# A change to a kernel

A Trainium2 kernel in raw Bass. Each change is traced through the code before it is run; then its result is given, and at the end why.

## The inputs

From the reference program:

~~~python
kernel_name = 'mk_seq_preln_d1_jaxref_r4_1ec1fd'
~~~

The reference program's inputs, by name, type and shape:

~~~text
L0_attn_u: float32 [2, 4096, 256]
L0_attn_W_in: float32 [4640, 256]
L0_attn_conv_w: float32 [4352, 4]
L0_attn_conv_b: float32 [4352]
L0_attn_z_bias: float32 [256]
L0_attn_D: float32 [32]
L0_attn_W_out: float32 [256, 256]
L0_ffn_weight: float32 [256, 256]
L0_ffn_bias: float32 [256]
L0_ffn_delta_w: float32 [256, 8]
L0_ffn_delta_act: float32 [1]
~~~

## The kernel

This version passes the check below. Parts that the changes do not touch are left out, as marked.

~~~python
from contextlib import ExitStack
import concourse.bass as bass
from concourse import mybir
ALU = mybir.AluOpType
ACT = mybir.ActivationFunctionType
F32, F16, BF16, I32 = mybir.dt.float32, mybir.dt.float16, mybir.dt.bfloat16, mybir.dt.int32
AX = mybir.AxisListType
P = 128
D = 256
KT = D // P
NH = 32
HD = D // NH
# ... lines 13 to 16 left out
NSUB = T // P
# ... lines 18 to 37 left out
class Steps:
    def __init__(self, sem, names, lead=0):
        self.sem, self.names, self.lead = sem, names.split(), lead
    def after(self, name, turn):
        return (turn + self.lead) * len(self.names) + self.names.index(name) + 1
    def turns(self, n):
        return (n + self.lead) * len(self.names)
class Dmas:
    def __init__(self, sem):
        self.sem = sem
    def done(self, n):
        return n * 16 + 16
def build(nc, u, w_in, conv_w, conv_b, z_bias, d_skip, w_out, f_w, f_b, f_dw, f_da, constf, constb, out):
    NB, L, _ = u.shape
    BPB = L // T
    NBLK = NB * BPB
    NG = NBLK * NP
    u_v = u.rearrange("b (n s p) d -> (b n) p s d", p=P, s=NSUB)
    out_v = out.rearrange("b (n h s p) d -> (b n) h p s d", p=P, s=NSUB // 2, h=2)
    with ExitStack() as ctx:
        def sb(name, shape, dt=F32):
            return ctx.enter_context(nc.sbuf_tensor(name, shape, dt))
        def sem(name):
            return ctx.enter_context(nc.semaphore(name))
        cs_d = nc.dram_tensor("cs_d", [NBLK, NH, 3, T], BF16).ap()
        ecs_d = nc.dram_tensor("ecs_d", [NBLK, NH, T], F32).ap()
        yd_d = nc.dram_tensor("yd_d", [NBLK, D, T], F32).ap()
        yo_d = nc.dram_tensor("yo_d", [NBLK, NP, P, P], F32).ap()
# ... lines 66 to 107 left out
        XRB = sb("XRB", [P, 2, 2 * D])
# ... lines 109 to 121 left out
        XR = [XRB[:, 0, :], XRB[:, 1, :]]
# ... lines 123 to 141 left out
        psN3 = psN.rearrange("n (a c) -> n a c", c=CS)
        psGb = psG.bitcast(BF16)[:, 0:512]
        ld_const, ld_fb, ld_rc = sem("ld_const"), sem("ld_fb"), sem("ld_rc")
        ld_w, ld_cw = [sem("ld_w0"), sem("ld_w1")], sem("ld_cw")
        ld_u, ld_uc, ld_y = sem("ld_u"), sem("ld_uc"), sem("ld_y")
        ld_rows = [sem("ld_rows0"), sem("ld_rows1")]
        st_cs, st_out = Dmas(sem("st_cs")), Dmas(sem("st_out"))
        st_y = [Dmas(sem("st_y0")), Dmas(sem("st_y1"))]
        ROW_DMAS, Y_DMAS, CS_DMAS, YST_DMAS = 2, 12, 5, 2
        zeroed = sem("zeroed")
        w_dve = Steps(sem("w_dve"), "max floor expo scale undo par")
        w_act = Steps(sem("w_act"), "scaled")
        t_pe = Steps(sem("t_pe"), "t")
        t_act = Steps(sem("t_act"), "high", lead=2)
        t_dve = Steps(sem("t_dve"), "low", lead=2)
        o_dve = Steps(sem("o_dve"), "wout amax floor expo inv step inv2 xs clip bits clamp up q wq wq2 wq3 "
                                    "p1 r1 p2 r2 p3")
        r_dve = Steps(sem("r_dve"), "b1 s1 b2 s2 b3")
        o_act = Steps(sem("o_act"), "tanh down up")
        o_pe = Steps(sem("o_pe"), "wout wq")
        l_dve = Steps(sem("l_dve"), "stats aggr eps norm0 norm1")
        l_pool = Steps(sem("l_pool"), "rstd")
        a_pe = Steps(sem("a_pe"), "ut0 ut1 a wdt d0 xt z0 z1")
        a_act = Steps(sem("a_act"), "uh0 uh1 abs e ln wd ecs wdt d0 xd z0 z1 ez lz sig", lead=1)
        a_dve = Steps(sem("a_dve"), "ul0 ul1 halo relu dt cs tail p1 r1 p2 r2 p3 dm", lead=1)
        a_pool = Steps(sem("a_pool"), "xw0 xw gz", lead=1)
        h_pe = Steps(sem("h_pe"), "xt d0", lead=1)
        h_act = Steps(sem("h_act"), "xd d0", lead=1)
        h_pool = Steps(sem("h_pool"), "xw0 xw xs", lead=1)
        f_pe = Steps(sem("f_pe"), "b c", lead=3)
        f_act = Steps(sem("f_act"), "b3 b2 c3 c2", lead=3)
        f_dve = Steps(sem("f_dve"), "b0 b1 c0 c1", lead=3)
        f_pool = Steps(sem("f_pool"), "b c", lead=3)
        b_pe = Steps(sem("b_pe"), "t s n d", lead=2)
        b_act = Steps(sem("b_act"), "btk lm", lead=2)
        b_dve = Steps(sem("b_dve"), "carry scan", lead=2)
# ... lines 178 to 186 stand in the diff
        blk = ctx.enter_context(nc.Block())
        N_CONST = 8 + 2 * NSUB + 3
        N_RC = 8
        def at(i):
            return bass.ds(i, 1)
        def conv_turn(b, v, last):
            return b * (NP + 1) + (v if v < 14 or last and v < 10 else v - 1) - (1 if last and v > 10 else 0)
        def first_block(b):
            return isinstance(b, int) and b == 0
        def pair_turn(b, j, last=False):
            return conv_turn(b, FRONT.index(j), last)
        def run_blocks(engine, body):
            body(0, 0, c=False, tail=False)
            body(1, 1, tail=False)
            if UNROLLED:
                for b in range(2, NBLK - 2):
                    body(b, b % 2)
            else:
                with engine.Fori(0, (NBLK - 4) // 2) as k:
                    for p in range(2):
                        body(k * 2 + 2 + p, p)
            body(NBLK - 2, 0, ln=False)
            body(NBLK - 1, 1, a=False, ln=False)
        @blk.sync
        def _(sync):
            for dmas in (st_out, st_cs, *st_y):
                sync.sem_inc(dmas.sem, dmas.done(0))
            def load_u(b):
                sync.wait_ge(a_pe.sem, a_pe.after("ut1", b - 1))
                sync.dma_start(LNU[:, :, :], u_v[b]).then_inc(ld_u, 16)
            def load_weights(c):
                if c >= 2:
# ... lines 219 to 254 left out
            def load_rows(b, j, g):
                e = j % 2
                if j == 0:
                    sync.wait_ge(st_cs.sem, st_cs.done((b + 1) * CS_DMAS))
# ... lines 259 to 264 left out
            def store_y(b, j, g):
# ... lines 266 to 268 left out
                sync.dma_start(yd_d[b][rows].rearrange("r (c l) -> c r l", l=Q), YSB[e][:, 0:Q]
                               ).then_inc(st_y[e].sem, 16)
                sync.dma_start(yo_d[b][j], YSB[e][:, Q:3 * Q]).then_inc(st_y[e].sem, 16)
            def store_sums(b):
                sync.wait_ge(a_dve.sem, a_dve.after("p3", b))
                for s in range(NSUB):
                    sync.dma_start(cs_d[b][:, :, s * P:(s + 1) * P], CSP[s * NH:(s + 1) * NH, :, :]
                                   ).then_inc(st_cs.sem, 16)
                sync.wait_ge(a_act.sem, a_act.after("ecs", b))
                sync.dma_start(ecs_d[b].rearrange("h (s t) -> s h t", s=NSUB), AB[:, 6, :]).then_inc(st_cs.sem, 16)
            def load_c(b):
                for e in range(2):
                    sync.wait_ge(st_y[e].sem, st_y[e].done((b + 1) * (NP // 2 * YST_DMAS)))
# ... lines 282 to 285 left out
                for half in range(2):
                    cols = slice(half * HT, (half + 1) * HT)
                    for ct in range(2):
                        pairs = yo_d[b].rearrange("j (s r) t -> s j r t", s=NSUB)[:, ct * (NP // 2):(ct + 1) * (NP // 2)]
                        for s in range(2):
                            sync.dma_start(YO[half][:, ct, s * P:(s + 1) * P],
                                           pairs[half * 2 + s, :, 0:16, :]).then_inc(ld_y, 16)
                    sync.dma_start(YD[half], yd_d[b].rearrange("(c p) t -> p c t", p=P)[:, :, cols]).then_inc(ld_y, 16)
                sync.wait_ge(c_dve.sem, c_dve.after("res1", b - 1))
                sync.dma_start(UC, u_v[b]).then_inc(ld_uc, 16)
            def store_c(b, half):
                sync.wait_ge(c_dve.sem, c_dve.after(f"out{half}", b))
                sync.dma_start(out_v[b][half], XR[half].rearrange("p (s d) -> p s d", s=2)).then_inc(st_out.sem, 16)
            def body(b, p, a=True, c=True, tail=True, ln=True):
                g0 = b * NP
                for v in range(SLOTS):
                    if v >= 2 and FRONT[v - 2] not in ("X", "Z"):
                        store_y(b, FRONT[v - 2], g0 + FRONT[v - 2])
                    if v < 2 and c:
                        store_y(b - 1, NP - 2 + v, g0 - 2 + v)
                    if FRONT[v] not in ("X", "Z") and not (FRONT[v] == NP - 1 and not a):
                        j = FRONT[v] + 1
                        load_rows(b if j < NP else b + 1, j % NP, g0 + j)
                    if v == 2 and c:
# ... lines 310 to 321 stand in the diff
            sync.dma_start(IDB[:, :], constb[:, 0:P]).then_inc(ld_const, 16)
            sync.dma_start(ONESB[:, :], constb[0:3, 640:768]).then_inc(ld_const, 16)
            sync.dma_start(FDA[:, :], f_da.rearrange("(a b) -> a b", a=1).broadcast_to([P, 1])).then_inc(ld_const, 16)
# ... lines 325 to 350 left out
            for i in range(3):
                sync.dma_start(FBP[i:i + 1, :], FBS[:, i, :]).then_inc(ld_fb, 16)
            run_blocks(sync, body)
# ... lines 354 to 359 stand in the diff
            sync.wait_ge(st_out.sem, st_out.done(NBLK * 2))
        def split(ap, q=QB):
            return ap.rearrange("p (n q) -> p n q", q=q)
        def halves(ap):
            return ap.rearrange("p (h t) -> p h t", h=2)
        def tap(tile, k):
            return tile[:, :, k + 1:k + 1 + HT]
        @blk.vector
        def _(dve):
# ... lines 369 to 374 left out
            for steps in (t_dve, a_dve, b_dve, m_dve, c_dve):
# ... lines 376 to 393 left out
            def l_norm(b, half):
                dve.wait_ge(l_pool.sem, l_pool.after("rstd", b))
                for s in (half * 2, half * 2 + 1):
# ... lines 397 to 447 left out
            def scan(b, j, g):
                if j == 0:
                    dve.wait_ge(a_act.sem, a_act.after("d0", b))
                if j == NP // 2:
                    dve.wait_ge(h_act.sem, h_act.after("d0", b))
# ... lines 453 to 463 left out
            def a_low(b, p, i):
# ... lines 465 to 467 left out
                v_.scalar_tensor_tensor(UT[p][:, :, 1, cols], split(psG, HT), U_SCALE, UT[p][:, :, 0, cols],
                                        ALU.mult, ALU.subtract).then_inc(a_dve.sem, 1)
            def a_halo(b, p):
                v_.tensor_scalar(UT[p][:, :, :, 0:HALO], UT[1 - p][:, :, :, T:T + HALO], keep[:, at(b * NP)], None,
                                 ALU.mult).then_inc(a_dve.sem, 1)
            def a_then(b):
                def then(ins, name):
                    ins.then_inc(a_dve.sem, 1)
                    dve.wait_ge(a_dve.sem, a_dve.after(name, b))
                return then
            def a_relu(b):
                dve.wait_ge(a_act.sem, a_act.after("abs", b))
                v_.tensor_scalar(AB[:, 0, :], psG[:, 0:P], UNDO[:, 4:5], 0.0, ALU.mult, ALU.max).then_inc(a_dve.sem, 1)
            def a_sums(b):
                then = a_then(b)
                dve.wait_ge(a_act.sem, a_act.after("ln", b))
                dve.wait_ge(a_dve.sem, a_dve.after("relu", b))
# ... lines 485 to 487 left out
                v_.tensor_tensor(split(AB[:, 7, :], Q), cs[:, :, Q - 1:Q].broadcast_to([P, 2, Q]), cs, ALU.subtract
                                 ).then_inc(a_dve.sem, 1)
            def a_parts(b):
                then = a_then(b)
                dve.wait_ge(st_cs.sem, st_cs.done(b * CS_DMAS))
# ... lines 493 to 496 left out
                v_.tensor_copy(CSP[:, 2, :], AB[:, 4, :]).then_inc(a_dve.sem, 1)
            def a_chunks(b):
                dve.wait_ge(a_act.sem, a_act.after("ecs", b))
                dve.wait_ge(h_pe.sem, h_pe.after("d0", b - 1))
                ends = split(AB[:, 6, :], Q)[:, :, Q - 1].unsqueeze(1).broadcast_to([P, NP * NSUB, 2])
                v_.tensor_tensor(DM[:, :, :, :].rearrange("h j s c -> h (j s) c"), ends,
                                 MK4[:, :, :].rearrange("h j s -> h (j s)").unsqueeze(2).broadcast_to([P, NP * NSUB, 2]),
                                 ALU.mult).then_inc(a_dve.sem, 1)
            def c_then(b):
                def then(ins, name):
                    ins.then_inc(c_dve.sem, 1)
                    dve.wait_ge(c_dve.sem, c_dve.after(name, b))
                return then
            def c_res(b, i):
                dve.wait_ge(ld_uc, (b + 1) * 16)
                dve.wait_ge(st_out.sem, st_out.done(b * 2 - 1 + i) if i else st_out.done(b * 2 - 1))
                dve.wait_ge(c_pe.sem, c_pe.after(f"wot{i}", b))
                v_.tensor_tensor(XR[i], psG, UC[:, 2 * i:2 * i + 2, :].rearrange("p s d -> p (s d)"), ALU.add
                                 ).then_inc(c_dve.sem, 1)
            def c_stats(b, i):
                dve.wait_ge(c_dve.sem, c_dve.after(f"res{i}", b))
                for s in range(2):
                    k = v_.bn_stats(STC[:, i, s, :], XR[i][:, s * D:(s + 1) * D])
                k.then_inc(c_dve.sem, 1)
            def c_sums(b, i):
                dve.wait_ge(c_dve.sem, c_dve.after(f"stats{i}", b))
                for s in range(2):
                    k = v_.bn_aggr(MVC[:, i, s, :], STC[:, i, s, :])
                k.then_inc(c_dve.sem, 1)
                dve.wait_ge(c_dve.sem, c_dve.after(f"aggr{i}", b))
                v_.tensor_scalar(VEC[:, i, :], MVC[:, i, :, 1], EPS, None, ALU.add).then_inc(c_dve.sem, 1)
# ... lines 528 to 538 left out
            def round_bits(then, x):
                then(v_.tensor_scalar(QM[:, :].bitcast(I32), QX[:, :].bitcast(I32), EXPONENT, None, ALU.bitwise_and),
                     "bits" + x)
            def round_clamp(then, x):
                then(v_.tensor_scalar(QM[:, :], QM[:, :], 1.0, 4.0, ALU.max, ALU.min), "clamp" + x)
            def round_up(then, x):
                then(v_.scalar_tensor_tensor(QX[:, :], QM[:, :], MAGIC, QX[:, :], ALU.mult, ALU.add), "up" + x)
            def round_down(then, x):
                then(v_.scalar_tensor_tensor(QX[:, :], QM[:, :], -MAGIC, QX[:, :], ALU.mult, ALU.add), "q" + x)
            def c_norm(b, i):
                dve.wait_ge(c_pool.sem, c_pool.after(f"rstd{i}", b))
                for s in range(2):
                    cols = slice(s * D, (s + 1) * D)
                    k = v_.tensor_scalar(QX[:, cols], XR[i][:, cols], MVC[:, i, s, 0:1], RSTDC[:, i, s:s + 1],
                                         ALU.subtract, ALU.mult)
                k.then_inc(c_dve.sem, 1)
                dve.wait_ge(c_dve.sem, c_dve.after(f"norm{i}", b))
                exponents(c_then(b), str(i), QX[:, :])
            def c_scale(b, i):
                c_then(b)(v_.scalar_tensor_tensor(split(QX[:, :]), split(QX[:, :]), FS[:, 2, 2 * NQB:2 * NQB + 1],
                                                  q_inv.unsqueeze(2).broadcast_to([P, 2 * NQB, QB]),
                                                  ALU.mult, ALU.mult), f"xs{i}")
                clipped(c_then(b), str(i))
            def c_quantised(b, i):
                dve.wait_ge(c_dve.sem, c_dve.after(f"q{i}", b))
                if i:
                    dve.wait_ge(c_pe.sem, c_pe.after("xqt0", b))
                else:
                    dve.wait_ge(c_pe.sem, c_pe.after("xqt1", b - 1))
                v_.tensor_tensor(split(XQ[:, :]), split(QX[:, :]),
                                 q_step.unsqueeze(2).broadcast_to([P, 2 * NQB, QB]), ALU.mult).then_inc(c_dve.sem, 1)
            def c_out(b, i):
                dve.wait_ge(c_pe.sem, c_pe.after(f"ffn{i}", b))
                v_.tensor_tensor(XR[i], psG, XR[i], ALU.add).then_inc(c_dve.sem, 1)
# ... lines 573 to 584 left out
            def o_round():
                round_bits(o_then, "")
                round_clamp(o_then, "")
                round_up(o_then, "")
# ... lines 589 to 612 left out
            def body(b, p, a=True, c=True, tail=True, ln=True):
                g0 = b * NP
                for v in range(SLOTS):
# ... lines 616 to 619 left out
                    tv = conv_turn(b, v, not a)
# ... lines 621 to 624 left out
                        conv_first(tv, 0, front, BC[front % 2][:, 0, :])
                    if v == 0 and a:
# ... lines 627 to 652 stand in the diff
                        masked(gb)
                    if front == "X":
                        if a:
                            conv_first(tv, 1, W_X, XC[1 - p][:, 1, :])
# ... lines 657 to 701 stand in the diff
                        o_round()
                    if v == 16 and not c:
# ... lines 704 to 715 left out
            v_.memset(UT[0][:, :, :, 0:HALO], 0.0).then_inc(a_dve.sem, 1)
            w_scales(1, 8)
            a_relu(0)
# ... lines 719 to 739 left out
            bias_parts()
            carry(0, 0)
# ... lines 742 to 747 stand in the diff
            c_quantised(NBLK - 2, 1)
            c_out(NBLK - 2, 1)
            t = NBLK - 1
            c_res(t, 0)
            c_stats(t, 0)
            c_sums(t, 0)
# ... lines 754 to 770 stand in the diff
            c_quantised(t, 1)
            c_out(t, 1)
        @blk.gpsimd
        def _(pool):
# ... lines 775 to 779 left out
            pool.sem_inc(f_pool.sem, f_pool.turns(-1))
            pool.wait_ge(zeroed, 2)
            def add_taps(tv, tile, dst):
                name = "bc"[tile]
                pool.wait_ge(f_dve.sem, f_dve.after(name + "1", tv))
                g_.tensor_tensor(dst, dst, TAP[tile][:, :], ALU.add).then_inc(f_pool.sem, 1)
            def root(dst, src, steps):
                g_.tensor_tensor(dst, src, POW[:, 0:src.shape[1]], ALU.pow).then_inc(steps.sem, 1)
            def weighted(ct, half, p):
                rows = slice(half * Q, (half + 1) * Q)
# ... lines 790 to 792 left out
                return g_.tensor_tensor(w[:, :, heads, half:16:2], x[:, :, heads, half * 16:half * 16 + HD],
# ... lines 794 to 800 left out
            def a_weighted(b, p):
                if not first_block(b):
                    pool.wait_ge(b_pe.sem, b_pe.after("n", b * NP - NP // 2 - 1))
                pool.wait_ge(a_act.sem, a_act.after("xd", b))
                weigh_halves(a_pool, b, p, 0)
            def h_weighted(b, p):
                pool.wait_ge(b_pe.sem, b_pe.after("n", b * NP - 1))
                pool.wait_ge(h_act.sem, h_act.after("xd", b))
                weigh_halves(h_pool, b, p, 1)
            def h_skip(b, p, ct):
                if ct == 0:
                    pool.wait_ge(h_pe.sem, h_pe.after("xt", b))
# ... lines 813 to 821 left out
            def c_step(b, name, p, i):
                cols = slice(i * HT, (i + 1) * HT)
                if name == "yo":
                    pool.wait_ge(ld_y, (b + 1) * (Y_DMAS * 16))
                    ins = g_.tensor_tensor(YO[i], YO[i], ECS[:, :, cols], ALU.mult)
                elif name == "yd":
                    pool.wait_ge(c_pool.sem, c_pool.after(f"yo{i}", b))
                    ins = g_.tensor_tensor(YO[i], YO[i], YD[i], ALU.add)
                elif name == "yx":
                    pool.wait_ge(h_pool.sem, h_pool.after("xs", b))
                    pool.wait_ge(c_pool.sem, c_pool.after(f"yd{i}", b))
                    ins = g_.tensor_tensor(YO[i], YO[i], XC[p][:, :, cols], ALU.add)
                else:
                    pool.wait_ge(a_pool.sem, a_pool.after("gz", b))
                    pool.wait_ge(c_pool.sem, c_pool.after(f"yx{i}", b))
                    ins = g_.tensor_tensor(YO[i], YO[i], GZ[p][:, :, cols], ALU.mult)
                ins.then_inc(c_pool.sem, 1)
            def c_root(b, i):
                pool.wait_ge(c_dve.sem, c_dve.after(f"eps{i}", b))
# ... lines 841 to 844 left out
            def body(b, p, a=True, c=True, tail=True, ln=True):
                for v in range(SLOTS):
                    front = FRONT[v]
                    tv = conv_turn(b, v, not a)
# ... lines 849 to 851 left out
                    elif front != "Z":
                        add_taps(tv, 0, BC[front % 2][:, 0, :])
# ... lines 854 to 874 stand in the diff
                        if a:
# ... lines 876 to 889 stand in the diff
                        h_skip(b, p, 1)
                    if v == 16 and a:
# ... lines 892 to 896 left out
            pool.wait_ge(f_pool.sem, f_pool.after("c", -1))
# ... lines 898 to 902 left out
            for i in range(2):
                for name in ("yo", "yd", "yx", "gate"):
                    c_step(NBLK - 1, name, 1, i)
            for i in range(2):
                c_root(NBLK - 1, i)
        @blk.scalar
        def _(act):
# ... lines 910 to 917 left out
            for steps in (t_act, a_act, h_act, b_act, y_act, c_act):
# ... lines 919 to 942 left out
            def conv_next(tv, tile, pair):
# ... lines 944 to 946 left out
                act.wait_ge(f_pool.sem, f_pool.after(name, tv - 1))
# ... lines 948 to 956 left out
            def outputs(j, g, n):
                e = j % 2
                act.wait_ge(st_y[e].sem, st_y[e].done(n))
# ... lines 960 to 968 left out
            def a_logs(b):
                act.wait_ge(a_act.sem, a_act.after("abs", b))
# ... lines 971 to 973 left out
            def a_decays(b):
                act.wait_ge(a_dve.sem, a_dve.after("tail", b))
                a_.activation(AB[:, 8, :], AB[:, 7, :], ACT.Exp).then_inc(a_act.sem, 1)
                act.wait_ge(st_cs.sem, st_cs.done(b * CS_DMAS))
                a_.activation(AB[:, 6, :], AB[:, 5, :], ACT.Exp).then_inc(a_act.sem, 1)
            def a_weights(b, p):
                if not first_block(b):
                    act.wait_ge(h_pool.sem, h_pool.after("xw", b - 2))
                act.wait_ge(a_pe.sem, a_pe.after("wdt", b))
                a_.activation(WDT[p][:, :, :].rearrange("p s h -> p (s h)"), psG[:, 0:P], ACT.Copy
                              ).then_inc(a_act.sem, 1)
# ... lines 985 to 988 left out
            def token_rows(ct):
                heads = slice(ct * (NH // 2), (ct + 1) * (NH // 2))
                for half in range(2):
                    rows = slice(half * Q, (half + 1) * Q)
                    x = XD[rows, :, :].rearrange("p s (h w) -> p s h w", w=32)
                    i = a_.activation(x[:, :, heads, half * 16:half * 16 + HD],
                                      psG[rows, :].rearrange("p (s h q) -> p s h q", s=NSUB, q=HD), ACT.Copy)
                return i
            def a_rows(b):
                if not first_block(b):
                    act.wait_ge(b_dve.sem, b_dve.after("scan", b * NP - NP // 2 - 1))
                act.wait_ge(a_pe.sem, a_pe.after("d0", b))
                decay_rows(0).then_inc(a_act.sem, 1)
            def a_tokens(b):
                if not first_block(b):
# ... lines 1004 to 1007 left out
            def h_tokens(b):
                act.wait_ge(y_pe.sem, y_pe.after("y", b * NP - 1))
                act.wait_ge(h_pool.sem, h_pool.after("xw", b - 1))
                act.wait_ge(h_pe.sem, h_pe.after("xt", b))
                token_rows(1).then_inc(h_act.sem, 1)
            def h_rows(b):
                act.wait_ge(b_dve.sem, b_dve.after("scan", b * NP - 1))
                act.wait_ge(h_pe.sem, h_pe.after("d0", b))
                decay_rows(1).then_inc(h_act.sem, 1)
# ... lines 1017 to 1038 left out
            def body(b, p, a=True, c=True, tail=True, ln=True):
                g0 = b * NP
                for v in range(SLOTS):
# ... lines 1042 to 1048 left out
                    tv = conv_turn(b, v, not a)
# ... lines 1050 to 1069 left out
                    if v == 1 and a:
                        a_high(b + 1, 1 - p, 1)
                    if v == 2 and a:
# ... lines 1073 to 1087 stand in the diff
                    if v == 15 and a:
                        a_exp(b + 1, 1 - p)
                    if front == "X":
# ... lines 1091 to 1104 left out
                    if v == 6 and a:
                        a_weights(b + 1, 1 - p)
# ... lines 1107 to 1121 left out
            a_decays(0)
            for i in range(3, 7):
                w_high(i)
            a_weights(0, 0)
# ... lines 1126 to 1146 left out
            c_tokens(NBLK - 2, 1)
            c_tokens(NBLK - 1, 0)
            c_tokens(NBLK - 1, 1)
        @blk.tensor
        def _(pe):
# ... lines 1152 to 1154 left out
            for steps in (h_pe, b_pe, y_pe, c_pe):
# ... lines 1156 to 1176 left out
            def project(ps_tile, w, p):
                for half in range(2):
                    i = products(ps_tile[:, half, 0:HALO + HT], w, UT[p], slice(half * HT, half * HT + HALO + HT))
                return i
            def project_z(ps_tile, w, p):
                for half in range(2):
                    i = products(ps_tile[:, half, 0:HT], w, UT[p], slice(half * HT + HALO, half * HT + HALO + HT))
                return i
            def tokens(tv, e, g):
                pe.wait_ge(f_pool.sem, f_pool.after("b", tv))
# ... lines 1187 to 1204 left out
            def decays(e, h):
                pe.wait_ge(ld_rows[e], (h + 1) * (ROW_DMAS * 16))
                out_t = psT.rearrange("p (h s l) -> p s h l", h=2, l=Q)
                for sub in range(NSUB):
                    for half in range(2):
                        c8 = sub * 2 + half
                        i = mm(out_t[half * Q:(half + 1) * Q, sub], RS[e][:, c8, :],
                               RM[e][:, c8, :].rearrange("r (h l) -> r h l", h=2), start=True, stop=True)
                i.then_inc(b_pe.sem, 1)
            def scores(tv, e, g):
                pe.wait_ge(f_pool.sem, f_pool.after("c", tv))
                pe.wait_ge(y_act.sem, y_act.after("ysb", g - 1))
                for sub in range(NSUB):
                    for half in range(2):
                        for h in range(2):
                            t = sub * P + half * Q
                            i = mm(psS[half * Q:(half + 1) * Q, h, sub * Q:(sub + 1) * Q],
# ... lines 1222 to 1224 left out
            def outputs(b, j, g):
                e = j % 2
                if j == 0:
                    pe.wait_ge(a_act.sem, a_act.after("xd", b))
                if j == NP // 2:
                    pe.wait_ge(h_act.sem, h_act.after("xd", b))
                pe.wait_ge(y_act.sem, y_act.after("ysb", g - 1))
                pe.wait_ge(m_dve.sem, m_dve.after("m", g))
                for half in range(2):
                    for sub in range(NSUB):
                        t = sub * P + half * Q
                        mm(psY[sub * 32:sub * 32 + 16, Q + half * Q:2 * Q + half * Q], SCR[:, j, :, 2 * sub + half],
# ... lines 1237 to 1243 left out
            def u_transpose(b, i):
                pe.wait_ge(l_dve.sem, l_dve.after("norm1" if i else "norm0", b))
# ... lines 1246 to 1250 left out
            def a_project(b, p):
                pe.wait_ge(a_act.sem, a_act.after("uh1", b))
                pe.wait_ge(a_dve.sem, a_dve.after("ul1", b))
# ... lines 1254 to 1257 left out
            def a_weights(b):
                pe.wait_ge(a_act.sem, a_act.after("wd", b))
                transpose(psG[:, 0:P], AB[:, 8, :]).then_inc(a_pe.sem, 1)
# ... lines 1261 to 1264 left out
            def a_rows(b):
                pe.wait_ge(a_dve.sem, a_dve.after("dm", b))
                decay_ends(0, a_pe)
            def h_rows(b):
                decay_ends(1, h_pe)
            def x_transpose(p, ct, steps):
                for s in range(NSUB):
                    i = transpose(psG[:, s * P:(s + 1) * P], XC[p][:, ct, s * P:(s + 1) * P])
                i.then_inc(steps.sem, 1)
            def c_project(b, i):
                pe.wait_ge(c_pool.sem, c_pool.after(f"gate{i}", b))
# ... lines 1276 to 1280 left out
            def c_transpose(b, i):
                pe.wait_ge(c_dve.sem, c_dve.after(f"xq{i}", b))
                for k in range(2 * KT):
                    x = transpose(psGb[:, k * P:(k + 1) * P], XQ[:, k * P:(k + 1) * P], IDB[:, :])
                x.then_inc(c_pe.sem, 1)
            def c_linear(b, i):
                pe.wait_ge(c_act.sem, c_act.after(f"xqt{i}", b))
                for s in range(2):
                    dst = psG[:, s * D:(s + 1) * D]
                    mm(dst, ONESB[:, :], FBP[:, :], start=True, stop=False)
                    for k in range(KT):
                        for part in range(3):
                            x = mm(dst, XQT[:, s * KT + k, :], WQT[:, k, part, :], start=False,
                                   stop=k == KT - 1 and part == 2)
                x.then_inc(c_pe.sem, 1)
            def body(b, p, a=True, c=True, tail=True, ln=True):
                g0 = b * NP
                def first(v):
                    if v == 0 and a:
                        if tail:
                            pe.wait_ge(c_dve.sem, c_dve.after("out0", b - 2))
                        elif c:
                            pe.wait_ge(o_dve.sem, o_dve.after("p3", 0))
                        else:
                            pe.wait_ge(a_act.sem, a_act.after("xd", b))
                        u_transpose(b + 1, 0)
                    if v == 1 and a:
                        pe.wait_ge(a_act.sem, a_act.after("uh0", b + 1))
                        pe.wait_ge(a_dve.sem, a_dve.after("ul0", b + 1))
# ... lines 1310 to 1339 stand in the diff
                            for ct in range(2):
                                i = transpose(psG[:, ct * D + k * P:ct * D + (k + 1) * P],
# ... lines 1342 to 1376 stand in the diff
                        for ot in range(2):
                            for k in range(KT):
                                i = transpose(psG[:, k * D + ot * P:k * D + (ot + 1) * P],
                                              QX[:, ot * D + k * P:ot * D + (k + 1) * P])
                        i.then_inc(o_pe.sem, 1)
                for v in range(SLOTS):
# ... lines 1383 to 1389 left out
                    tv = conv_turn(b, v, not a)
# ... lines 1391 to 1394 left out
                    elif front == "X":
                        if a:
                            pe.wait_ge(f_dve.sem, f_dve.after("b1", tv - 1))
                            pe.wait_ge(a_dve.sem, a_dve.after("halo", b + 1))
                            project(psB, WALL[:, W_X, 0], 1 - p).then_inc(f_pe.sem, 1)
                    else:
                        pe.wait_ge(f_dve.sem, f_dve.after("b1", tv - 1))
                        if v == 0:
                            pe.wait_ge(a_dve.sem, a_dve.after("halo", b))
# ... lines 1404 to 1436 left out
            pe.wait_ge(a_dve.sem, a_dve.after("ul0", 0))
# ... lines 1438 to 1440 left out
            pe.wait_ge(a_dve.sem, a_dve.after("halo", 0))
# ... lines 1442 to 1445 left out
            pe.wait_ge(a_act.sem, a_act.after("abs", 0))
            pe.wait_ge(a_dve.sem, a_dve.after("relu", 0))
            a_weights(0)
            pe.wait_ge(a_act.sem, a_act.after("wdt", 0))
            a_rows(0)
            pe.wait_ge(a_act.sem, a_act.after("d0", 0))
            pe.wait_ge(f_pool.sem, f_pool.after("b", -1))
            x_transpose(0, 0, a_pe)
# ... lines 1454 to 1465 left out
            last = NBLK - 1
# ... lines 1467 to 1471 left out
            pe.wait_ge(c_dve.sem, c_dve.after("out0", last - 1))
            c_transpose(last - 1, 1)
            outputs(last, NP - 1, NG - 1)
            c_linear(last - 1, 1)
            pe.wait_ge(c_dve.sem, c_dve.after("out1", last - 1))
            c_project(last, 0)
            pe.wait_ge(c_dve.sem, c_dve.after("res0", last))
            c_project(last, 1)
            pe.wait_ge(c_dve.sem, c_dve.after("res1", last))
            c_transpose(last, 0)
            c_linear(last, 0)
            pe.wait_ge(c_dve.sem, c_dve.after("out0", last))
# ... lines 1484 to 1528 left out
~~~

## The check

Each version is built for the chip and then run in the instruction-level simulator with its race detector on. The run must end, and the outputs must be finite and agree with the reference within bounds. A version can fail by a data race, a semaphore race, a deadlock, NaN or inf, wrong values, a read of memory that it has not written, or a refusal by the build. The simulator fills memory that was never written with NaN and refuses most reads of bytes that still belong to an earlier tile. The race detector takes semaphore waits and drains, with what follows from them, as order. Queue order serves between TensorE's matmuls and transposes, except in the row-tile case below; on another engine it does not order a compute instruction's write after an earlier compute instruction's read, whatever the distance. It also counts as data races, when nothing orders them, two engines on one PSUM bank and 32-partition quadrant, reads included; two matmuls from different row tiles of one tiling mode into one bank and quadrant; and two Pool instructions in which different Q7 cores both read or both write the same 16 partitions, the cores being counted from each operand's start partition. A wait on an engine's compute instruction covers its earlier compute instructions. Most reads of SBUF or PSUM bytes last written under another tensor's name are refused, padding included.

## Change 1, to the kernel above

~~~diff
--- before.py
+++ after.py
@@ -178,9 +178,9 @@
         m_dve = Steps(sem("m_dve"), "m", lead=2)
         y_pe = Steps(sem("y_pe"), "y", lead=2)
         y_act = Steps(sem("y_act"), "ysb", lead=2)
-        c_dve = Steps(sem("c_dve"), "res0 stats0 aggr0 eps0 res1 norm0 amax0 floor0 expo0 inv0 step0 xs0 clip0 "
-                                    "bits0 clamp0 up0 q0 stats1 xq0 aggr1 eps1 norm1 amax1 floor1 expo1 inv1 step1 "
-                                    "xs1 clip1 bits1 out0 clamp1 up1 q1 xq1 out1", lead=1)
+        c_dve = Steps(sem("c_dve"), "res0 stats0 aggr0 eps0 res1 norm0 amax0 floor0 expo0 inv0 step0 xs0 clip0 stats1 "
+                                    "bits0 clamp0 up0 q0 xq0 aggr1 eps1 norm1 amax1 floor1 expo1 inv1 step1 "
+                                    "out0 xs1 clip1 bits1 clamp1 up1 q1 xq1 out1", lead=1)
         c_act = Steps(sem("c_act"), "xqt0 xqt1", lead=1)
         c_pe = Steps(sem("c_pe"), "wot0 wot1 xqt0 ffn0 xqt1 ffn1", lead=1)
         c_pool = Steps(sem("c_pool"), "yo0 yd0 yx0 gate0 yo1 yd1 yx1 gate1 rstd0 rstd1", lead=1)
@@ -310,12 +310,12 @@
                         load_c(b - 1)
                     if v == 2 and ln:
                         load_u(b + 2)
-                    if v == 5 and a:
+                    if v == 0 and tail:
+                        store_c(b - 2, 0)
+                    if v == 6 and a:
                         store_sums(b + 1)
-                    if v == 5 and tail:
+                    if v == 9 and tail:
                         store_c(b - 2, 1)
-                    if v == 17 and c:
-                        store_c(b - 1, 0)
             sync.dma_start(LNU[:, :, :], u_v[0]).then_inc(ld_u, 16)
             load_weights(0)
             sync.dma_start(CF[:, :], constf).then_inc(ld_const, 16)
@@ -354,6 +354,7 @@
             store_y(NBLK - 1, NP - 2, NG - 2)
             store_y(NBLK - 1, NP - 1, NG - 1)
             load_c(NBLK - 1)
+            store_c(NBLK - 2, 0)
             store_c(NBLK - 2, 1)
             store_c(NBLK - 1, 0)
             store_c(NBLK - 1, 1)
@@ -627,26 +628,28 @@
                         a_low(b + 1, 1 - p, 0)
                     if v == 1 and a:
                         a_low(b + 1, 1 - p, 1)
+                    if v == 2 and a:
+                        a_relu(b + 1)
                     if v == 3 and a:
                         a_sums(b + 1)
-                    if v == 5 and tail:
+                    if v == 8 and tail:
                         c_out(b - 2, 1)
-                    if v == 7 and c:
+                    if v == 10 and c:
                         c_res(b - 1, 0)
-                    if v == 9 and c:
+                    if v == 11 and c:
+                        c_stats(b - 1, 0)
+                        c_sums(b - 1, 0)
                         c_res(b - 1, 1)
-                    if v == 8 and c:
-                        c_stats(b - 1, 0)
-                    if v == 11 and c:
+                    if v == 13 and c:
                         c_scale(b - 1, 0)
-                    if v == 13 and c:
+                    if v == 14 and c:
                         c_stats(b - 1, 1)
-                    if v == 14 and c:
+                        round_bits(c_then(b - 1), "0")
+                        round_clamp(c_then(b - 1), "0")
+                    if v == 15 and c:
                         c_sums(b - 1, 1)
-                    if v == 15 and c:
-                        c_norm(b - 1, 1)
-                    if v == 16 and c:
-                        c_scale(b - 1, 1)
+                    if v == 17 and c:
+                        c_out(b - 1, 0)
                     if has_back:
                         scan(bb, back, gb)
                         carry((back + 1) % NP, gb + 1)
@@ -657,45 +660,41 @@
                     elif front != "Z":
                         conv_first(tv, 1, front, BC[front % 2][:, 1, :])
                     if v == 0 and tail:
-                        round_clamp(c_then(b - 2), "1")
-                        round_up(c_then(b - 2), "1")
+                        c_scale(b - 2, 1)
                     if v == 1 and a:
                         a_halo(b + 1, 1 - p)
                     if v == 1 and tail:
+                        round_bits(c_then(b - 2), "1")
+                        round_clamp(c_then(b - 2), "1")
+                    if v == 2 and tail:
+                        round_up(c_then(b - 2), "1")
+                    if v == 3 and tail:
                         round_down(c_then(b - 2), "1")
-                    if v == 2 and tail:
-                        c_quantised(b - 2, 1)
-                    if v == 2 and a:
-                        a_relu(b + 1)
                     if v == 4 and a:
                         a_parts(b + 1)
                     if v == 5 and a:
                         a_chunks(b + 1)
-                    if v == 5 and ln:
+                    if v == 5 and tail:
+                        c_quantised(b - 2, 1)
+                    if v == 6 and ln:
                         l_begin(b + 2)
                         l_stats(b + 2, (0, 1))
-                    if v == 6 and ln:
+                    if v == 7 and ln:
                         l_stats(b + 2, (2, 3))
+                    if v == 8 and ln:
                         l_sums(b + 2)
-                    if v == 8 and c:
-                        c_sums(b - 1, 0)
-                    if v == 8 and ln:
+                    if v == 9 and ln:
                         l_norm(b + 2, 0)
-                    if v == 9 and ln:
+                    if v == 10 and ln:
                         l_norm(b + 2, 1)
-                    if v == 10 and c:
+                    if v == 12 and c:
                         c_norm(b - 1, 0)
-                    if v == 11 and c:
-                        round_bits(c_then(b - 1), "0")
-                        round_clamp(c_then(b - 1), "0")
-                    if v == 12 and c:
+                    if v == 14 and c:
                         round_up(c_then(b - 1), "0")
                         round_down(c_then(b - 1), "0")
-                    if v == 13 and c:
                         c_quantised(b - 1, 0)
-                    if v == 17 and c:
-                        round_bits(c_then(b - 1), "1")
-                        c_out(b - 1, 0)
+                    if v == 16 and c:
+                        c_norm(b - 1, 1)
                     if v == 7 and not c:
                         o_scale()
                     if v == 11 and not c:
@@ -742,6 +741,8 @@
             run_blocks(dve, body)
             scan(NBLK - 1, NP - 1, NG - 1)
             masked(NG - 1)
+            c_scale(NBLK - 2, 1)
+            round_bits(c_then(NBLK - 2), "1")
             round_clamp(c_then(NBLK - 2), "1")
             round_up(c_then(NBLK - 2), "1")
             round_down(c_then(NBLK - 2), "1")
@@ -754,17 +755,17 @@
             c_res(t, 1)
             c_norm(t, 0)
             c_scale(t, 0)
+            c_stats(t, 1)
             round_bits(c_then(t), "0")
             round_clamp(c_then(t), "0")
             round_up(c_then(t), "0")
             round_down(c_then(t), "0")
-            c_stats(t, 1)
             c_quantised(t, 0)
             c_sums(t, 1)
             c_norm(t, 1)
+            c_out(t, 0)
             c_scale(t, 1)
             round_bits(c_then(t), "1")
-            c_out(t, 0)
             round_clamp(c_then(t), "1")
             round_up(c_then(t), "1")
             round_down(c_then(t), "1")
@@ -854,21 +855,21 @@
                     if v == 4:
                         pool.wait_ge(f_pool.sem, f_pool.after("b", tv))
                         h_weighted(b, p)
-                    if v == 5 and c:
+                    if v == 6 and c:
                         c_step(b - 1, "yd", 1 - p, 0)
-                    if v == 6 and c:
+                    if v == 7 and c:
                         c_step(b - 1, "gate", 1 - p, 0)
-                    if v == 7 and ln:
+                    if v == 8 and c:
+                        c_step(b - 1, "yd", 1 - p, 1)
+                    if v == 9 and ln:
                         l_root(b + 2)
-                    if v == 7 and c:
-                        c_step(b - 1, "yo", 1 - p, 1)
-                    if v == 8 and c:
-                        c_step(b - 1, "yx", 1 - p, 1)
                     if v == 9 and c:
+                        c_step(b - 1, "gate", 1 - p, 1)
+                    if v == 12 and c:
                         c_root(b - 1, 0)
-                    if v == 15 and c:
+                    if v == 16 and c:
                         c_root(b - 1, 1)
-                    if v == 13 and a:
+                    if v == 15 and a:
                         pool.wait_ge(f_pool.sem, f_pool.after("b", tv))
                         a_weighted(b + 1, 1 - p)
                     if front == "X":
@@ -876,14 +877,14 @@
                             add_taps(tv, 1, XC[1 - p][:, 1, :])
                     elif front != "Z":
                         add_taps(tv, 1, BC[front % 2][:, 1, :])
-                    if v == 4 and c:
+                    if v == 5 and c:
                         c_step(b - 1, "yo", 1 - p, 0)
-                    if v == 5 and c:
+                    if v == 6 and c:
                         c_step(b - 1, "yx", 1 - p, 0)
                     if v == 7 and c:
-                        c_step(b - 1, "yd", 1 - p, 1)
+                        c_step(b - 1, "yo", 1 - p, 1)
                     if v == 8 and c:
-                        c_step(b - 1, "gate", 1 - p, 1)
+                        c_step(b - 1, "yx", 1 - p, 1)
                     if v == 10:
                         h_skip(b, p, 0)
                     if v == 11:
@@ -1073,15 +1074,15 @@
                         a_abs(b + 1)
                     if v == 3:
                         h_tokens(b)
-                    if v == 4 and tail:
+                    if v == 4:
+                        h_rows(b)
+                    if v == 5 and a:
+                        a_decays(b + 1)
+                    if v == 7 and tail:
                         c_tokens(b - 2, 1)
-                    if v == 4 and a:
-                        a_decays(b + 1)
-                    if v == 6:
-                        h_rows(b)
-                    if v == 10 and a:
+                    if v == 12 and a:
                         a_rows(b + 1)
-                    if v == 12 and a:
+                    if v == 13 and a:
                         a_tokens(b + 1)
                     if v == 15 and c:
                         c_tokens(b - 1, 0)
@@ -1310,30 +1311,47 @@
                         u_transpose(b + 1, 1)
                     if v == 2 and a:
                         a_project(b + 1, 1 - p)
-                    if v == 6 and a:
-                        pe.wait_ge(h_act.sem, h_act.after("d0", b))
-                        a_weights(b + 1)
-                    if v == 7 and c:
+                    if v == 3:
                         if a:
+                            pe.wait_ge(a_act.sem, a_act.after("abs", b + 1))
+                            pe.wait_ge(a_dve.sem, a_dve.after("relu", b + 1))
+                        else:
+                            pe.wait_ge(c_dve.sem, c_dve.after("out0", b - 2))
+                        pe.wait_ge(f_pool.sem, f_pool.after("c", -1 if first_block(b) else conv_turn(b - 1, 10, False)))
+                        x_transpose(p, 1, h_pe)
+                    if v == 4:
+                        pe.wait_ge(h_act.sem, h_act.after("xd", b))
+                        h_rows(b)
+                    if v == 9 and c:
+                        if tail:
+                            pe.wait_ge(c_dve.sem, c_dve.after("out1", b - 2))
+                        else:
                             pe.wait_ge(a_act.sem, a_act.after("wdt", b + 1))
-                        else:
-                            pe.wait_ge(h_act.sem, h_act.after("d0", b))
-                        if not tail:
                             pe.wait_ge(o_dve.sem, o_dve.after("p3", 0))
                         c_project(b - 1, 0)
-                    if v == 9 and c:
+                    if v == 11 and c:
                         pe.wait_ge(c_dve.sem, c_dve.after("res0", b - 1))
                         c_project(b - 1, 1)
-                    if v == 10 and a:
+                    if v == 12 and a:
                         if c:
                             pe.wait_ge(c_dve.sem, c_dve.after("res1", b - 1))
                         else:
                             pe.wait_ge(o_dve.sem, o_dve.after("wout", 0))
                         a_rows(b + 1)
-                    if v == 12 and a:
+                    if v == 13 and a:
                         pe.wait_ge(a_act.sem, a_act.after("d0", b + 1))
                         pe.wait_ge(f_pool.sem, f_pool.after("b", conv_turn(b, 10, False)))
                         x_transpose(1 - p, 0, a_pe)
+                    if v == 15 and c:
+                        if a:
+                            pe.wait_ge(a_act.sem, a_act.after("xd", b + 1))
+                        else:
+                            pe.wait_ge(c_dve.sem, c_dve.after("res1", b - 1))
+                        c_transpose(b - 1, 0)
+                    if v == 16 and c:
+                        if not tail:
+                            pe.wait_ge(ld_fb, 48)
+                        c_linear(b - 1, 0)
                     if v == 7 and not c:
                         pe.wait_ge(a_act.sem, a_act.after("wdt", b + 1))
                         for k in range(KT):
@@ -1342,35 +1360,17 @@
                                               WO[:, k, ct * P:(ct + 1) * P])
                         i.then_inc(o_pe.sem, 1)
                 def second(v):
-                    if v == 2:
+                    if v == 5 and a:
+                        pe.wait_ge(h_act.sem, h_act.after("d0", b))
+                        a_weights(b + 1)
+                    if v == 6 and tail:
                         if a:
-                            pe.wait_ge(a_act.sem, a_act.after("abs", b + 1))
-                            pe.wait_ge(a_dve.sem, a_dve.after("relu", b + 1))
+                            pe.wait_ge(a_act.sem, a_act.after("wdt", b + 1))
                         else:
-                            pe.wait_ge(c_dve.sem, c_dve.after("out0", b - 2))
-                        pe.wait_ge(f_pool.sem, f_pool.after("c", -1 if first_block(b) else conv_turn(b - 1, 10, False)))
-                        x_transpose(p, 1, h_pe)
-                    if v == 3 and tail:
-                        pe.wait_ge(h_act.sem, h_act.after("xd", b))
+                            pe.wait_ge(h_act.sem, h_act.after("d0", b))
                         c_transpose(b - 2, 1)
-                    if v == 4 and tail:
+                    if v == 7 and tail:
                         c_linear(b - 2, 1)
-                    if v == 5:
-                        if tail:
-                            pe.wait_ge(c_dve.sem, c_dve.after("out1", b - 2))
-                        else:
-                            pe.wait_ge(h_act.sem, h_act.after("xd", b))
-                        h_rows(b)
-                    if v == 14 and c:
-                        if a:
-                            pe.wait_ge(a_act.sem, a_act.after("xd", b + 1))
-                        else:
-                            pe.wait_ge(c_dve.sem, c_dve.after("res1", b - 1))
-                        c_transpose(b - 1, 0)
-                    if v == 15 and c:
-                        if not tail:
-                            pe.wait_ge(ld_fb, 48)
-                        c_linear(b - 1, 0)
                     if v == 14 and not c:
                         pe.wait_ge(a_act.sem, a_act.after("xd", b + 1))
                         pe.wait_ge(o_dve.sem, o_dve.after("wq3", 0))
~~~

### Trace

1. Hunks in order.
- `c_dve` names reordered: `stats1` before `bits0`, `out0` between `step1` and `xs1`.
- Sync: `store_c(b-2,0)` at v0, `store_sums` at v6, `store_c(b-2,1)` at v9; an extra `store_c(NBLK-2,0)` after the loop (XR, `st_out`).
- Vector, before and after the scan: relu, c and l steps move (psG, QX, QM, XR, STC, MVC, LNU).
- Vector tail: two steps added, `c_stats(t,1)` and `c_out(t,0)` moved.
- Pool: c steps, `l_root`, `c_root`, `a_weighted` move.
- Scalar: `h_rows`, `a_decays`, `c_tokens(b-2,1)`, `a_rows`, `a_tokens` move.
- Tensor: most psG users are reslotted in `first` and `second`.

2. Does the Vector engine emit `c_dve` in the order of the names? Body b: v0 xs1 clip1; v1 bits1 clamp1; v2 up1; v3 q1; v5 xq1; v8 out1, all of b-2. Then for b-1: v10 res0; v11 stats0 aggr0 eps0 res1; v12 norm0..step0; v13 xs0 clip0; v14 stats1 bits0 clamp0, then up0 q0 xq0; v15 aggr1 eps1; v16 norm1..step1; v17 out0. The next body begins with xs1. That is the list exactly. Body 0 has none, body 1 runs res0..out0 of block 0, body 2 starts with its xs1.

3. Tail. Body NBLK-1 ends with out0 of NBLK-2. Then come `c_scale(NBLK-2, 1)` (xs1, clip1), bits1, clamp1, up1, q1, xq1, out1. For t: res0 stats0 aggr0 eps0 res1 norm0.. xs0 clip0 stats1 bits0 clamp0 up0 q0 xq0 aggr1 eps1 norm1.. out0 xs1 ... out1. The order matches.

4. Pool order against "yo0 yd0 yx0 gate0 yo1 yd1 yx1 gate1 rstd0 rstd1": v5 yo0, v6 yd0 then yx0, v7 gate0 then yo1, v8 yd1 then yx1, v9 gate1, v12 rstd0, v16 rstd1. It matches. `c_root` at v12 needs eps0 (v11); `c_norm` after the v12 scan needs rstd0. For half 1: eps1 v15, root v16, norm late in v16. No circle.

5. Where is the Z slot, since `a_tokens` and the Tensor `xt` move to 13? `conv_turn` maps v=13 and v=14 both to 13, so Z is one of them. The old Pool code at v13 waits on `f_pool.after("b", tv)` with tv=13; were Z 13, that increment would come only at v14 on the same queue, a self-deadlock. So Z is 14. Then a_pe xt (13) precedes z0, a_act xd (13) precedes z0, and `a_weighted` at v15 waits on turn 14, just issued. gz is at v16 at the earliest, after xw, if the left-out lines 892 to 896 under `if v == 16 and a:` hold it.

6. psG chain in a middle body, writer and next wait. v0 ut0 waits out0(b-2), read at v17 of the previous body. v1 waits uh0, ul0. v2 a waits uh1, ul1. v3 xt waits abs, relu. v4 d0 waits h_act xd. second(5) wdt waits h_act d0. second(6) waits a_act wdt. second(7) ffn1 follows `xqt1`. v9 wot0 waits out1(b-2). v11 waits res0. v12 waits res1. v13 waits a_act d0. v15 waits a_act xd. v16 ffn0 follows xqt0, read by out0. Every reader is waited for before the next writer. `a_relu` itself waits on abs, so the Scalar and Vector reads of that bank do not meet.

7. The same chain at the edges. Body 0: v7 `wout` waits wdt, v12 waits o_dve wout, second(14) waits xd. Body 1: v0 waits p3; v9 takes the else branch and waits wdt(2) and p3. Body NBLK-1: v3 waits out0(b-2), v4 waits xd, second(6) takes `h_act.after("d0", b)`, v9 waits out1(b-2), v15 waits res1(b-1). All closed. After the loop `u` work is absent and `pe.wait_ge(... "out0", last - 1)` stays.

8. Can the early `a_relu` at v2 hang? The Vector engine waits on abs, Scalar at v2, whose input is `a_project` in first(2), which waits on ul1 from Vector v1. `a_high` at v1 stands in the adjacent Scalar lines and is of the same shape. Work in front of it on Scalar is left out, but that same spot already serves v1's low half, with `a_low` on the Vector side before the scan. No cycle appears in the printed lines.

9. Slot order of the other waits. c_transpose(b-2,1) in second(6) needs xq1 (Vector v5); Scalar `c_tokens` v7; c_linear second(7); out1 v8; store v9. For half 0: xq0 v14, transpose v15, tokens v15, linear v16, out0 v17. `a_chunks` at v5 needs ecs (Scalar v5) and h_pe d0 (first(4)); `h_rows` needs xd (Scalar v3). `store_sums` at v6 needs p3 (v4) and ecs (v5). Each producer is at or before its consumer.

10. XR reuse and `st_out`. `c_res(B,0)` waits for 2B-1 stores, i.e. through (B-1,0), now issued at v0 of body B+1, before v10. `c_res(B,1)` waits for 2B, the last issued at v9, before v11. Is the count ambiguous, with both stores in flight? The Trainium skill warns that two in-flight DMAs sharing a semaphore can fill each other's count. The printed stores keep the issue sequence (0, then 1) and the same waits after the change; no printed wait ordered these completions before the change either, so the diff neither adds nor removes this exposure. It remains a residual risk, with unseen `load_c` lines in between. In the tail, `load_c(NBLK-1)` needs res1(NBLK-2), already past, so the added store cannot be blocked by `c_res(t,0)`.

11. Same-engine write after read on QX: norm1 writes QX after xq0 read it. Between them `c_sums` waits on aggr1, issued after xq0, and a wait covers earlier instructions. xs1 after out0: QX comes from norm1 and the exponent steps, handed `c_then`, which waits; `exponents` is left out. STC half 1 has its own slice, and `c_sums` waits on stats1.

12. XC[1-p]: yx1(b-1) reads it on Pool at v8, now after `add_taps(8,1)`; the X conv writes it at v10. What orders them? In bodies with ln, `l_root` (Pool v9, after yx1) is waited on by `l_norm(b+2,0)` at Vector v9. In body NBLK-2 ln is False, while X runs.

13. For that body: Scalar's `conv_next` has `act.wait_ge(f_pool.sem, f_pool.after(name, tv - 1))`, i.e. "b" of turn 9, issued at Pool v9 after yx1. Tensor waits only on `f_dve` b1 before refilling psB, so Vector's b1 must come after Scalar's tap reads, and both engines read the same banks, so they need an order. If b0 waits on `conv_next`'s f_act step, Vector's write is ordered. The lines of `conv_first` are left out; the bank rule and the psB wait both point to Scalar first. Tile 1 is covered by "c" of turn 9 in the same manner.

14. LayerNorm: stats v6 and v7, sums v8, root v9, norms v9 and v10, transposes at v0 and v1 of the next body; `l_dve` order is kept. `a_rows` and `a_tokens` move later, and the scan of pair 0 of b+1 comes only in the next body.

15. Weighing: counts, bank chain, edges and slot order all close. The riskiest new access is the X conv's write to XC in body NBLK-2 after the later yx1; Vector's part of it is closed by the `f_pool` wait in `conv_next`, with part of that route unseen. The forecast is that the version passes.

Verdict before the run: it passes the check (chance of passing: 82 in 100).

### Result

The version failed with a semaphore race.

~~~text
SemaphoreRace: DVE (I-7823) waits for semaphore $112 st_out >= 480, which can be met by SP (I-2137) (incremented it to 480) and also by SP (I-2139) (incremented it to 496): on hardware the wait may pass after either.
~~~

## Trying a fix

With `done(n)` = 16n + 16, DVE's 480 is `done(29)`: `c_res(15, 0)`, in the tail, counting stores through `store_c(14, 0)`. SP's 496 is `store_c(14, 1)`. That store waits only for `out1`, which DVE issues before `c_res(t, 0)`, so its increment is not ordered after the wait. It must follow all of (14, 0)'s increments, which queue order across DMA engines does not give. In the loop `load_c` likely gives it: its `st_y` waits cover a `store_y` queued between the half-0 store and `load_c`. The added `store_c(NBLK - 2, 0)` stands after `load_c(NBLK - 1)`, with no completion wait before the next store. A repair must queue it ahead of the last `store_y` pair, restoring the old sequence; other printed `st_out` waits need no change.

~~~diff
--- before.py
+++ after.py
@@ -352,8 +352,8 @@
                 sync.dma_start(FBP[i:i + 1, :], FBS[:, i, :]).then_inc(ld_fb, 16)
             run_blocks(sync, body)
+            store_c(NBLK - 2, 0)
             store_y(NBLK - 1, NP - 2, NG - 2)
             store_y(NBLK - 1, NP - 1, NG - 1)
             load_c(NBLK - 1)
-            store_c(NBLK - 2, 0)
             store_c(NBLK - 2, 1)
             store_c(NBLK - 1, 0)
~~~

The `st_y` waits in `load_c(NBLK - 1)` now cover stores queued behind `store_c(14, 0)`, so `store_c(14, 1)` should follow the complete 480. Store counts stay unchanged. The new risk is a hang if `out0` of block 14 needed the last two `store_y` calls; DVE issues it at v17, and the earlier kernel also stored it before them. A fault later in the tail could still be hidden, but a pass is likely. Chance of passing: 88 in 100.

The patched version passed the check.

The run confirms that `st_out` no longer races; the patched version was not run on a chip. The patch cures the fault, but `load_c(NBLK - 1)` now also stands behind the wait for `out0`. Two claims are too strong: "It must follow" (following DVE's wait would also serve) and "A repair must queue it ahead of the last `store_y` pair" (between the two calls, as in the loop, or a semaphore per half would do).

## Why change 1 failed

When DMAs share a semaphore, the increment of a later one that the wait does not count is safe only after the wait or after the increments counted. The message and the Trainium skill's DMA page give the reason: a later DMA's engine increments can fill an earlier one's count. Before the change, the `st_y` waits in `load_c` covered stores queued behind the half 0 store. By that page an increment lands only after every earlier write from its engine, and the 128-row `yo_d` store uses all 16 engines, so the half 1 store came after all of the half 0 increments. On a chip `c_res(15, 0)` could overwrite `XR[0]` while block 14's half 0 is still being read (not run).

The trace in hindsight. Step 10 went wrong. It asked the right question and cited the skill's warning, then closed on "no printed wait ordered these completions before the change either, so the diff neither adds nor removes this exposure". That is false: the printed `st_y` waits in `load_c` ordered them, and the diff took this order away in the tail. The step treated keeping the issue sequence as enough, though the diff moved the half 0 store from v17 of the last body, ahead of `load_c(NBLK - 1)`, to directly before the half 1 store.

For the tail it tested only whether the added store could be blocked, not which increments could meet `c_res(t, 0)`. Setting t to NBLK-1 shows a wait for 2t-1 stores while 2t may be in flight.

A shared count is not a fault by itself: the patched version keeps it and passes. Step 15 left this risk out of its ranking and said that the counts all close, which the `st_out` count did not.

To carry over. When a change moves DMAs that share a completion semaphore, check for each wait whether a later one can already be in flight, the epilogue included. If it can, look for a wait that orders it after the counted increments; a wait on another semaphore, for a DMA queued behind the earlier one, may serve if that DMA runs on every engine that the earlier one uses. Without such an order a count that leaves the later DMA out does not identify the earlier DMA, whatever the issue order.
